# A change to a kernel

A Trainium2 kernel in Tile for eight cores. Each change is traced through the code before it is run; then its result is given, and at the end why.

## The inputs

From the reference program:

~~~python
kernel_name = 'mk_prb_d2_jaxref_r8_de883c'
~~~

The reference program's inputs, by name, type and shape, before any split over the cores:

~~~text
L0_attn_x: bfloat16 [32, 256, 128]
L0_attn_Wq: bfloat16 [128, 128]
L0_attn_bq: bfloat16 [128]
L0_attn_Wk: bfloat16 [128, 128]
L0_attn_bk: bfloat16 [128]
L0_attn_Wv: bfloat16 [128, 128]
L0_attn_bv: bfloat16 [128]
L0_attn_Wo: bfloat16 [128, 128]
L0_attn_bo: bfloat16 [128]
L0_ffn_gate_w: bfloat16 [8, 128]
L0_ffn_gate_b: bfloat16 [8]
L0_ffn_w1: bfloat16 [8, 512, 128]
L0_ffn_b1: bfloat16 [8, 512]
L0_ffn_w2: bfloat16 [8, 128, 512]
L0_ffn_b2: bfloat16 [8, 128]
L1_attn_W_qkv: bfloat16 [128, 384]
L1_attn_b_qkv: bfloat16 [384]
L1_attn_ln_w: bfloat16 [128]
L1_attn_ln_b: bfloat16 [128]
L1_ffn_shared_w1: bfloat16 [512, 128]
L1_ffn_shared_w2: bfloat16 [128, 512]
L1_ffn_experts_w1: bfloat16 [8, 512, 128]
L1_ffn_experts_w2: bfloat16 [8, 128, 512]
L1_ffn_gate_w: bfloat16 [8, 128]
~~~

## The kernel

This version passes the check below.

~~~python
import contextlib
import numpy as np
import concourse.bass as bass
from concourse import mybir
BF = mybir.dt.bfloat16
HF = mybir.dt.float16
F32 = mybir.dt.float32
ALU = mybir.AluOpType
ACT = mybir.ActivationFunctionType
AX = mybir.AxisListType
RG = [list(range(8))]
ALL = ("core_a", "core_b", "hbm")
CAP = 64
def input_shard_spec():
    return {
        "L0_attn_x": (None, ALL, None),
        "L0_ffn_w1": (ALL, None, None),
        "L0_ffn_w2": (ALL, None, None),
        "L1_ffn_experts_w1": (ALL, None, None),
        "L1_ffn_experts_w2": (ALL, None, None),
    }
def _consts():
    p = np.arange(128)
    m8 = ((p[:, None] % 64) // 8 == np.arange(8)[None])
    m4 = ((p[:, None] % 32) // 8 == np.arange(4)[None])
    cf = np.concatenate([m8, m4, (p[:, None] % 64) + 1], axis=1).astype(np.float32)
    ident = np.eye(128)
    upper = p[:, None] < p[None]
    iota = np.broadcast_to(np.arange(1, CAP + 1)[None], (128, CAP))
    ch = np.concatenate([ident, upper, iota], axis=1).astype(np.float16)
    k, q = p[:, None], p[None]
    same = (k // 32 == q // 32)
    own = (same & (k % 32 <= q % 32)) / 64.0
    halo = (same & (k % 32 > q % 32)) / 64.0
    hb = np.stack([halo * (c > 0) for c in range(8)])
    return cf, ch, own.astype(np.float32), hb.astype(np.float32)
def kernel(tc, ins, outs):
    nc = tc.nc
    V, S, G, T, D = nc.vector, nc.scalar, nc.gpsimd, nc.tensor, nc.sync
    full = lambda t: t[tuple(slice(None) for _ in t.shape)]
    ins = {k: full(v) for k, v in ins.items()}
    out = full(outs[0])
    cf_np, ch_np, own_np, halo_np = _consts()
    cf_d = nc.inline_tensor(cf_np, name="cf_tab")
    ch_d = nc.inline_tensor(ch_np, name="ch_tab")
    own_d = nc.inline_tensor(own_np, name="own_tab")
    halo_d = nc.inline_tensor(halo_np, name="halo_tab")
    st = contextlib.ExitStack()
    with st:
        sb = st.enter_context(tc.sbuf_pool(name="sb", bufs=1))
        wk = st.enter_context(tc.sbuf_pool(name="wk", bufs=2))
        ps = st.enter_context(tc.psum_pool(name="ps", bufs=2))
        dr = st.enter_context(tc.tile_pool(name="dr", bufs=1, space=bass.MemoryType.DRAM))
        def pst(shape, dt=F32, tag="mm"):
            return ps.tile(shape, dt, name="pt", tag=tag, bufs={"mm": 3, "sc": 2, "d": 1}[tag])
        epst = sb.tile([128, 1], F32, name="epst")
        V.memset(epst[:], 1e-5)
        warm = sb.tile([128, 1], F32, name="warm")
        S.activation(out=warm[:], in_=epst[:], func=ACT.Sqrt, bias=epst[:])
        x_sb = sb.tile([128, 8, 128], BF, name="x_sb")
        xv = ins["L0_attn_x"].flatten_outer_dims().rearrange("(p j) d -> p j d", j=8)
        D.dma_start(out=x_sb[:, 0:4, :], in_=xv[:, 0:4, :])
        S.dma_start(out=x_sb[:, 4:8, :], in_=xv[:, 4:8, :])
        ch = sb.tile([128, 256 + CAP], HF, name="ch")
        D.dma_start(out=ch[:], in_=ch_d[:, :])
        cf = sb.tile([128, 13], F32, name="cf")
        S.dma_start(out=cf[:], in_=cf_d[:, :])
        wnat = sb.tile([128, 4, 128], BF, name="wnat", tag="wnat")
        for i, n in ((1, "Wk"), (2, "Wv"), (0, "Wq"), (3, "Wo")):
            D.dma_start(out=wnat[:, i, :], in_=ins["L0_attn_" + n])
        bqk = sb.tile([128, 4], BF, name="bqk")
        D.dma_start(out=bqk[:, 1:2], in_=ins["L0_attn_bk"].unsqueeze(1))
        D.dma_start(out=bqk[:, 0:1], in_=ins["L0_attn_bq"].unsqueeze(1))
        rows = sb.tile([128, 5, 128], BF, name="rows")
        def bcast(q, dst, src):
            q.dma_start(out=dst, in_=src.unsqueeze(0).broadcast_to([128, src.shape[0]]))
        bcast(D, rows[:, 0, :], ins["L0_attn_bv"])
        wl = sb.tile([128, 24, 128], BF, name="wl", tag="wl")
        S.dma_start(out=wl[:, 0:4, :], in_=ins["L0_ffn_w1"].rearrange("e (n p) d -> p (e n) d", p=128))
        S.dma_start(out=wl[:, 4:8, :], in_=ins["L0_ffn_w2"].rearrange("e d (n p) -> d (e n) p", p=128))
        gnat = sb.tile([16, 128], BF, name="gnat")
        D.dma_start(out=gnat[0:8, :], in_=ins["L0_ffn_gate_w"])
        D.dma_start(out=gnat[8:16, :], in_=ins["L1_ffn_gate_w"])
        gb = sb.tile([128, 8], BF, name="gb")
        bcast(D, gb[:], ins["L0_ffn_gate_b"])
        b1n = sb.tile([32, 128], BF, name="b1n")
        D.dma_start(out=b1n[:], in_=ins["L0_ffn_b1"].rearrange("e (n p) -> (e n) p", p=128))
        b2p = sb.tile([128, 1024], BF, name="b2p")
        bcast(D, b2p[:], ins["L0_ffn_b2"].flatten())
        bcast(D, rows[:, 1, :], ins["L0_attn_bo"])
        bcast(D, rows[:, 2, :], ins["L1_attn_b_qkv"][256:384])
        bcast(D, rows[:, 3, :], ins["L1_attn_ln_w"])
        bcast(D, rows[:, 4, :], ins["L1_attn_ln_b"])
        D.dma_start(out=wl[:, 8:12, :], in_=ins["L1_ffn_experts_w1"].rearrange("e (n p) d -> p (e n) d", p=128))
        D.dma_start(out=wl[:, 12:16, :], in_=ins["L1_ffn_experts_w2"].rearrange("e d (n p) -> d (e n) p", p=128))
        D.dma_start(out=wl[:, 16:20, :], in_=ins["L1_ffn_shared_w1"].rearrange("(n p) d -> p n d", p=128))
        D.dma_start(out=wl[:, 20:24, :], in_=ins["L1_ffn_shared_w2"].rearrange("d (n p) -> d n p", p=128))
        pid = D.partition_id()
        wqkv = sb.tile([128, 384], BF, name="wqkv")
        D.dma_start(out=wqkv[:], in_=ins["L1_attn_W_qkv"])
        D.dma_start(out=bqk[:, 2:4], in_=ins["L1_attn_b_qkv"][0:256].rearrange("(n p) -> p n", p=128), allow_slow_non_contiguous=True)
        masks = sb.tile([128, 2, 128], F32, name="masks")
        D.dma_start(out=masks[:, 0, :], in_=own_d[:, :])
        D.dma_start(out=masks[:, 1, :], in_=halo_d[bass.ds(pid, 1), :, :].flatten_outer_dims())
        idh = ch[:, 0:128]
        upp = ch[:, 128:256]
        iot = ch[:, 256:256 + CAP]
        m8 = cf[:, 0:8]
        m4 = cf[:, 8:12]
        sl1 = cf[:, 12:13]
        idb = sb.tile([128, 128], BF, name="idb")
        V.tensor_copy(out=idb[:], in_=idh)
        oneh = sb.tile([128, 128], HF, name="oneh")
        G.memset(oneh[:], 1.0)
        oneb = sb.tile([128, 128], BF, name="oneb")
        G.memset(oneb[:], 1.0)
        class Norm:
            def __init__(self, src):
                self.src = src
                self.xn = sb.tile([128, 8, 128], HF, name="xn", tag="xn")
                self.xT = sb.tile([128, 1024], HF, name="xT", tag="xT")
                self.mv, self.rs, self.pt = {}, {}, {}
            def stats(self, h):
                stt = wk.tile([128, 4, 6], F32, name="stt", tag="stt")
                mv = self.mv[h] = wk.tile([128, 4, 2], F32, name="mv", tag="mv")
                for i in range(4):
                    V.bn_stats(out=stt[:, i, :], in_=self.src[:, 4 * h + i, :])
                for i in range(4):
                    V.bn_aggr(out=mv[:, i, :], in_=stt[:, i, :])
            def rstd(self, h):
                rs = self.rs[h] = wk.tile([128, 4], F32, name="rs", tag="rs")
                S.activation(out=rs[:], in_=self.mv[h][:, :, 1], func=ACT.Sqrt, bias=epst[:])
                V.reciprocal(out=rs[:], in_=rs[:])
            def apply(self, h, pool=()):
                pt = self.pt[h] = pst([128, 4, 128], HF)
                for i in range(4):
                    j = 4 * h + i
                    (G if i in pool else V).tensor_scalar(out=self.xn[:, j, :], in0=self.src[:, j, :], scalar1=self.mv[h][:, i, 0:1], scalar2=self.rs[h][:, i:i + 1], op0=ALU.subtract, op1=ALU.mult)
                for i in range(4):
                    T.transpose(out=pt[:, i, :], in_=self.xn[:, 4 * h + i, :], identity=idh)
            def evac(self, h, eng):
                dst = self.xT[:].rearrange("d (p j) -> d p j", j=8)[:, :, 4 * h:4 * h + 4]
                src = self.pt[h][:].rearrange("d j p -> d p j")
                if eng is S:
                    S.copy(out=dst, in_=src)
                else:
                    V.tensor_copy(out=dst, in_=src)
        wT = sb.tile([128, 4, 128], BF, name="wT")
        for i in (1, 2, 0, 3):
            pt = pst([128, 128], BF)
            T.transpose(out=pt[:], in_=wnat[:, i, :], identity=idb[:])
            S.copy(out=wT[:, i, :], in_=pt[:])
        wo4 = sb.tile([128, 4, 128], BF, name="wo4")
        for i in range(4):
            G.tensor_scalar(out=wo4[:, i, :], in0=wT[:, 3, :], scalar1=m4[:, i:i + 1], scalar2=None, op0=ALU.mult)
        bf32 = sb.tile([128, 4], F32, name="bf32")
        V.tensor_copy(out=bf32[:, 0:2], in_=bqk[:, 0:2])
        n0 = Norm(x_sb)
        n0.stats(0)
        n0.rstd(0)
        n0.stats(1)
        n0.rstd(1)
        n0.apply(0)
        n0.evac(0, S)
        n0.apply(1)
        n0.evac(1, V)
        xn0, xT0 = n0.xn, n0.xT
        kall = sb.tile([128, 8, 1024], HF, name="kall", tag="E11")
        w0all = sb.tile([128, 8, 1024], BF, name="w0all", tag="w0")
        vall_d = dr.tile([8, 128, 1024], HF, name="vall_d")
        w1_d = dr.tile([8, 128, 1024], BF, name="w1_d")
        kvd = dr.tile([8, 128, 2048], HF, name="kvd")
        od = [dr.tile([8, 128, 512], BF, name=f"od{c}") for c in range(2)]
        cc = st.enter_context(tc.collective(replica_groups=RG, shared_outs=[kall[:], w0all[:], vall_d[:], w1_d[:], kvd[:], od[0][:], od[1][:]], sems=7))
        sems = list(cc.sems)
        def gather(out_ap, in_ap, pat):
            sem = sems.pop(0)
            inc = cc.remote_dma_broadcast_einops(out_ap, in_ap, remote_sem=sem, repeat=pat)
            cc.wait_inc(sem, inc, acquire=[out_ap])
        SB_, DR_ = "R p f -> S p R f", "R p f -> S R p f"
        ET = mybir.EngineType
        st.enter_context(tc.manual_schedule(engines={ET.PE, ET.Activation, ET.DVE, ET.Pool}))
        kT = sb.tile([128, 1024], HF, name="kT", tag="kT")
        for h in range(2):
            hs = slice(h * 512, (h + 1) * 512)
            pt = pst([128, 512])
            T.matmul(out=pt[:], lhsT=wT[:, 1, :], rhs=xT0[:, hs], start=True, stop=True)
            if h == 0:
                S.activation(out=kT[:, hs], in_=pt[:], func=ACT.Identity, bias=bf32[:, 1:2])
            else:
                V.tensor_scalar(out=kT[:, hs], in0=pt[:], scalar1=bf32[:, 1:2], scalar2=None, op0=ALU.add)
        gather(kall[:], kT[:], SB_)
        wtl = sb.tile([128, 24, 128], BF, name="wtl")
        def wt_transpose(h, eng):
            pt = pst([128, 512], BF)
            for i in range(4):
                T.transpose(out=pt[:, i * 128:(i + 1) * 128], in_=wl[:, 4 * h + i, :], identity=idb[:])
            dst = wtl[:, 4 * h:4 * h + 4, :].rearrange("p n d -> p (n d)")
            if eng is S:
                S.copy(out=dst, in_=pt[:])
            else:
                V.tensor_copy(out=dst, in_=pt[:])
        wt_transpose(0, S)
        wt_transpose(1, V)
        gather(w0all[:], wtl[:, 0:8, :].rearrange("p n d -> p (n d)"), SB_)
        qT = sb.tile([128, 1024], HF, name="qT", tag="qT")
        for h in range(2):
            hs = slice(h * 512, (h + 1) * 512)
            pt = pst([128, 512])
            T.matmul(out=pt[:], lhsT=wT[:, 0, :], rhs=xT0[:, hs], start=True, stop=True)
            S.activation(out=qT[:, hs], in_=pt[:], func=ACT.Identity, bias=bf32[:, 0:1])
        vt = sb.tile([128, 8, 128], HF, name="vt", tag="vt")
        for h in range(2):
            pt = pst([128, 512])
            for i in range(4):
                T.matmul(out=pt[:, i * 128:(i + 1) * 128], lhsT=xT0[:, (4 * h + i) * 128:(4 * h + i + 1) * 128], rhs=wT[:, 2, :], start=True, stop=True)
            V.tensor_tensor(out=vt[:, 4 * h:4 * h + 4, :], in0=pt[:].rearrange("p (i d) -> p i d", d=128), in1=rows[:, 0:1, :].broadcast_to([128, 4, 128]), op=ALU.add)
        gather(vall_d[:], vt[:].rearrange("p n d -> p (n d)"), DR_)
        gT = sb.tile([128, 16], HF, name="gT")
        pt = pst([128, 16], BF)
        T.transpose(out=pt[:], in_=gnat[:], identity=idb[0:16, 0:16])
        V.tensor_copy(out=gT[:], in_=pt[:])
        b1T = sb.tile([128, 32], F32, name="b1T")
        pt = pst([128, 32], BF)
        T.transpose(out=pt[:], in_=b1n[:], identity=idb[0:32, 0:32])
        V.tensor_copy(out=b1T[:], in_=pt[:])
        qbd = sb.tile([128, 32, 2, 8, 16], HF, name="qbd", tag="qbd")
        qv = qT[:].rearrange("p (b s q j) -> p b s q j", s=4, q=2, j=4)
        for qh in range(2):
            for j in range(8):
                V.tensor_scalar(out=qbd[:, :, qh, j, :].rearrange("p b (s j) -> p b s j", j=4), in0=qv[:, :, :, qh, :], scalar1=m8[:, j:j + 1], scalar2=None, op0=ALU.mult)
        for h in range(2, 6):
            wt_transpose(h, S)
        gather(w1_d[:], wtl[:, 8:16, :].rearrange("p n d -> p (n d)"), DR_)
        def gate_logits(xT, col):
            pt = pst([128, 64])
            xTs = xT[:].rearrange("d (p j) -> d j p", j=8)
            for j in range(8):
                T.matmul(out=pt[:, j * 8:(j + 1) * 8], lhsT=xTs[:, j, :], rhs=gT[:, col:col + 8], start=True, stop=True)
            return pt
        def rank(selh, gsz, name):
            pt = pst([128, 8, 8])
            T.matmul(out=pt[:].rearrange("p j e -> p (j e)"), lhsT=upp, rhs=selh[:].rearrange("p j e -> p (j e)"), start=True, stop=(gsz == 1))
            if gsz == 2:
                sv = selh[:].rearrange("p (a t) e -> p a t e", t=2)
                pv = pt[:].rearrange("p (a t) e -> p a t e", t=2)
                T.matmul(out=pv[:, :, 1, :], lhsT=oneh[:], rhs=sv[:, :, 0, :], start=False, stop=True)
            pe = sb.tile([128, 2, 8, 8], HF, name="pe_" + name, tag="pe")
            V.scalar_tensor_tensor(out=pe[:, 0, :, :], in0=pt[:], scalar=1.0, in1=selh[:], op0=ALU.add, op1=ALU.mult)
            return pe
        def rows_t(pe, ng, name):
            tp = pst([64, 2, 128], HF)
            ts = sb.tile([64, 2, 128], HF, name="ts_" + name, tag="ts")
            for k in range(ng):
                T.transpose(out=tp[:, k, :], in_=pe[:, k, :, :].rearrange("p j e -> p (j e)"), identity=idh)
            V.tensor_copy(out=ts[:, 0:ng, :], in_=tp[:, 0:ng, :])
            return ts
        def rows_bcast(ts, ng, gsz, dst, name):
            rd = dr.tile([ng, 8, 8, 128], HF, name="rd_" + name)
            for k in range(ng):
                D.dma_start(out=rd[k], in_=ts[:, k, :])
                for h in range(2):
                    src = rd[k].rearrange("(a h t) e c -> h a t e c", h=2, t=gsz)[h]
                    D.dma_start(out=dst[k][64 * h:64 * h + 64, :], in_=src.flatten().unsqueeze(0).broadcast_to([64, 4096]) if False else
                                src.rearrange("a t e c -> a (t e c)").unsqueeze(0).broadcast_to([64, 8 // (2 * gsz), gsz * 1024]))
        pt = gate_logits(xT0, 0)
        lg = sb.tile([128, 8, 8], F32, name="lg")
        V.tensor_tensor(out=lg[:], in0=pt[:].rearrange("p (i e) -> p i e", e=8), in1=gb[:].unsqueeze(1).broadcast_to([128, 8, 8]), op=ALU.add)
        mx = sb.tile([128, 8], F32, name="mx")
        V.tensor_reduce(out=mx[:], in_=lg[:], axis=AX.X, op=ALU.max)
        sel0 = sb.tile([128, 8, 8], HF, name="sel0")
        V.tensor_tensor(out=sel0[:], in0=lg[:], in1=mx[:].unsqueeze(2).broadcast_to([128, 8, 8]), op=ALU.is_equal)
        pe0 = rank(sel0, 2, "l0")
        ts0 = rows_t(pe0, 1, "l0")
        pb0 = sb.tile([128, 4096], HF, name="pb0", tag="pb0")
        rows_bcast(ts0, 1, 2, [pb0], "l0")
        kre = sb.tile([128, 32, 256], HF, name="kre", tag="kre")
        for c in range(4):
            V.tensor_copy(out=kre[:, 8 * c:8 * c + 8, :].rearrange("p b (r s) -> p b r s", s=32),
                          in_=kall[:].rearrange("p r (b s) -> p b r s", s=32)[:, 8 * c:8 * c + 8, :, :])
        vall = sb.tile([128, 2, 4, 1024], HF, name="vall", tag="vall")
        for R in range(8):
            D.dma_start(out=vall[32 * (R % 4):32 * (R % 4) + 32, R // 4, :, :], in_=vall_d[R].rearrange("(b4 s) f -> s b4 f", s=32))
        vv = vall[:].rearrange("p k b4 (i d) -> p k b4 i d", d=128)
        x1 = sb.tile([128, 8, 128], F32, name="x1")
        def l0_dispatch(r):
            P0 = sb.tile([128, 8, 8, CAP], HF, name="P0", tag="P0")
            xp0 = sb.tile([128, 8, 4, CAP], HF, name="xp0", tag="xp0")
            pe = pe0
            if r:
                pe = sb.tile([128, 2, 8, 8], HF, name="per", tag="per")
                V.tensor_scalar(out=pe[:, 0], in0=pe0[:, 0], scalar1=float(-CAP * r), scalar2=None, op0=ALU.add)
            def build(j):
                V.tensor_tensor(out=P0[:, j, :, :], in0=iot.unsqueeze(1).broadcast_to([128, 8, CAP]),
                                in1=pe[:, 0, j, :].unsqueeze(2).broadcast_to([128, 8, CAP]), op=ALU.is_equal)
            def one(a):
                pt = pst([128, 512])
                for t in range(2):
                    j = 2 * a + t
                    T.matmul(out=pt[:], lhsT=xn0[:, j, :], rhs=P0[:, j, :, :].rearrange("p e s -> p (e s)"), start=(t == 0), stop=(t == 1))
                V.tensor_copy(out=xp0[:, :, a, :], in_=pt[:].rearrange("d (e s) -> d e s", s=CAP))
            return xp0, build, one
        def l0_steps(xp0, r):
            y0 = sb.tile([128, 8, 2, 128], HF, name="y0", tag="wl")
            steps = []
            st_ = {}
            def up(e, hp_):
                def mm():
                    pt = st_[e, hp_] = pst([128, 2, 256])
                    for k in range(2):
                        hb = 2 * hp_ + k
                        T.matmul(out=pt[:, k, :], lhsT=w0all[:, e, hb * 128:(hb + 1) * 128], rhs=xp0[:, e, :, :].rearrange("d a s -> d (a s)"), start=True, stop=True)
                def ev():
                    if hp_ == 0:
                        st_[e] = wk.tile([128, 4, 256], BF, name="h0", tag="h0")
                    h0, pt = st_[e], st_[e, hp_]
                    for k in range(2):
                        hb = 2 * hp_ + k
                        bb = b1T[:, e * 4 + hb:e * 4 + hb + 1]
                        if hp_ == 0:
                            S.activation(out=h0[:, hb, :], in_=pt[:, k, :], func=ACT.Relu, bias=bb)
                        else:
                            V.tensor_scalar(out=h0[:, hb, :], in0=pt[:, k, :], scalar1=bb, scalar2=0.0, op0=ALU.add, op1=ALU.max)
                return mm, ev
            def down(e):
                def mm():
                    h0 = st_[e]
                    pt = st_[e, 2] = pst([128, 2, 128])
                    for a in range(2):
                        for hb in range(4):
                            T.matmul(out=pt[:, a, :], lhsT=h0[:, hb, a * 128:(a + 1) * 128], rhs=w0all[:, e, 512 + hb * 128:512 + (hb + 1) * 128], start=(hb == 0), stop=(hb == 3))
                def ev():
                    V.tensor_tensor(out=y0[:, e, :, :], in0=st_[e, 2][:], in1=b2p[:, e * 128:(e + 1) * 128].unsqueeze(1).broadcast_to([128, 2, 128]), op=ALU.add)
                return mm, ev
            for e in range(8):
                steps += [up(e, 0), up(e, 1)]
                if e:
                    steps.append(down(e - 1))
            steps.append(down(7))
            def mask():
                st_["PT"] = sb.tile([128, 4096], HF, name="PT0", tag="P0")
                V.tensor_scalar(out=st_["PT"][:], in0=pb0[:], scalar1=float(-CAP * r), scalar2=sl1, op0=ALU.add, op1=ALU.is_equal)
            def comb(a):
                def mm():
                    PTv = st_["PT"][:].rearrange("p (a t e c) -> p a t e c", a=2, t=2, e=8)
                    pp = st_["c", a] = pst([128, 2, 512], tag="sc")
                    for t in range(2):
                        for e in range(8):
                            for h in range(2):
                                T.matmul(out=pp[:, h, t * 128:t * 128 + 128], lhsT=PTv[64 * h:64 * h + 64, a, t, e, :], rhs=y0[64 * h:64 * h + 64, e, a, :], start=(e == 0), stop=(e == 7))
                def ev():
                    V.tensor_tensor(out=x1[:, 4 * a:4 * a + 4, :].rearrange("p (h t) d -> p h (t d)", h=2), in0=st_["c", a][:, :, 0:256],
                                    in1=x1[:, 4 * a:4 * a + 4, :].rearrange("p (h t) d -> p h (t d)", h=2), op=ALU.add)
                return mm, ev
            return steps, mask, [comb(0), comb(1)]
        E = [sb.tile([128, 32, 256], BF, name=f"E{c}", tag=f"E{c // 2}{c % 2}") for c in range(4)]
        hT = sb.tile([128, 4, 2, 512], HF, name="hT")
        R_sb = sb.tile([128, 4, 256], BF, name="R_sb")
        sps, dpt, hps = {}, {}, {}
        def scores(n):
            qh, kh, bq = n // 16, n // 8 % 2, n % 8
            sp = sps[n] = pst([128, 2, 4, 128], tag="sc")
            for b4 in range(4):
                b = 4 * bq + b4
                for g in range(2):
                    T.matmul(out=sp[:, g, b4, :], lhsT=kre[64 * g:64 * g + 64, b, 128 * kh:128 * kh + 128],
                             rhs=qbd[64 * g:64 * g + 64, b, qh, :, :].rearrange("p h q -> p (h q)"), start=True, stop=True)
        def expo(n):
            c, bq = n // 8, n % 8
            Ec = E[c]
            S.activation(out=Ec[:, 4 * bq:4 * bq + 4, :].rearrange("p b (g c) -> p g b c", g=2), in_=sps.pop(n)[:], func=ACT.Exp)
            if n % 8 != 7:
                sm2 = wk.tile([128, 2, 256], BF, name="sm2", tag="sm2", bufs=3)
                G.tensor_tensor(out=sm2[:], in0=Ec[:, 4 * bq:4 * bq + 2, :], in1=Ec[:, 4 * bq + 2:4 * bq + 4, :], op=ALU.add)
                sps[-n - 1] = sm2
        def dsum(n):
            c, bq = n // 8, n % 8
            if bq == 0:
                dpt[c] = pst([128, 256], tag="d")
            if n % 8 != 7:
                sm2 = sps.pop(-n - 1)
                src = [sm2[:, t, :] for t in range(2)]
            else:
                src = [E[c][:, 4 * bq + t, :] for t in range(4)]
            for t, m in enumerate(src):
                T.matmul(out=dpt[c][:], lhsT=idb[:], rhs=m, start=(bq == 0 and t == 0), stop=(bq == 7 and t == len(src) - 1))
        def recip(c):
            dcl = sb.tile([128, 256], F32, name="dcl", tag="wnat")
            V.tensor_scalar(out=dcl[:], in0=dpt[c][:], scalar1=1e-20, scalar2=1e30, op0=ALU.max, op1=ALU.min)
            V.reciprocal(out=dcl[:], in_=dcl[:])
            V.tensor_copy(out=R_sb[:, c, :], in_=dcl[:])
        def mul(c, q, eng=None):
            (eng or V).tensor_tensor(out=E[c][:, 4 * q:4 * q + 4, :].bitcast(HF), in0=E[c][:, 4 * q:4 * q + 4, :],
                                     in1=R_sb[:, c:c + 1, :].broadcast_to([128, 4, 256]), op=ALU.mult)
        def av(qh, q, eng):
            if q % 2 == 0:
                hps[qh] = pst([128, 8, 64])
            hp = hps[qh]
            for b4 in range(4):
                b = 4 * q + b4
                for kh in range(2):
                    for g in range(4):
                        T.matmul(out=hp[32 * g:32 * g + 32, b % 8, :], lhsT=vv[:, kh, b4, q, 32 * g:32 * g + 32],
                                 rhs=E[2 * qh + kh][:, b, 64 * g:64 * g + 64].bitcast(HF), start=(kh == 0), stop=(kh == 1), tile_position=(0, 32 * g))
            if q % 2:
                dst = hT[:, :, qh, :].rearrange("p h (b q) -> p h b q", q=16)[:, :, 4 * q - 4:4 * q + 4, :]
                src = hp[:].rearrange("p b (h q) -> p h b q", q=16)
                if eng is S:
                    S.copy(out=dst, in_=src)
                else:
                    V.tensor_copy(out=dst, in_=src)
        wops = {}
        def wo(qh):
            pt = wops[qh] = pst([128, 4, 128])
            for i in range(4):
                for hh in range(4):
                    T.matmul(out=pt[:, i, :], lhsT=hT[:, hh, qh, :].rearrange("k (p j) -> k j p", j=4)[:, i, :], rhs=wo4[:, hh, :], start=(hh == 0), stop=(hh == 3))
        def wo_add(qh):
            V.tensor_tensor(out=x1[:, 4 * qh:4 * qh + 4, :], in0=wops[qh][:], in1=x1[:, 4 * qh:4 * qh + 4, :], op=ALU.add)
        xp0, p0_build, p0_apply = l0_dispatch(0)
        steps, mask0, combs = l0_steps(xp0, 0)
        n1 = Norm(x1)
        scores(0)
        for j in range(4):
            p0_build(j)
        pend = None
        for n in range(32):
            if n < 31:
                scores(n + 1)
            expo(n)
            if pend:
                pend()
                pend = None
            if n > 1:
                dsum(n - 2)
            if n % 8 == 1 and n > 8:
                recip(n // 8 - 1)
            if n >= 10:
                c, q = (n - 10) // 8, (n - 10) % 8
                mul(c, q)
                if c == 1 and q:
                    av(0, q - 1, V)
                if c == 2 and q == 0:
                    av(0, 7, V)
            if n < 4:
                p0_build(4 + n)
            if 3 <= n < 7:
                p0_apply(n - 3)
            if n == 7:
                G.tensor_tensor(out=x1[:], in0=x_sb[:], in1=rows[:, 1:2, :].broadcast_to([128, 8, 128]), op=ALU.add)
                V.tensor_copy(out=bf32[:, 2:4], in_=bqk[:, 2:4])
            if n == 28:
                mask0()
            if n >= 8 and steps:
                mm, pend = steps.pop(0)
                mm()
        pend()
        S.activation(out=warm[:], in_=warm[:], func=ACT.Sqrt, bias=epst[:])
        dsum(30)
        dsum(31)
        assert not steps
        combs[0][0]()
        wo(0)
        recip(3)
        mul(2, 6)
        mul(2, 7)
        for q in range(8):
            mul(3, q, G if q in (3, 6) else V)
        for q in range(8):
            av(1, q, S)
            if q == 1:
                combs[1][0]()
        combs[0][1]()
        wo_add(0)
        n1.stats(0)
        combs[1][1]()
        wo(1)
        wo_add(1)
        n1.stats(1)
        n1.rstd(0)
        n1.rstd(1)
        n1.apply(0)
        n1.evac(0, S)
        n1.apply(1)
        n1.evac(1, S)
        S.activation(out=warm[:], in_=warm[:], func=ACT.Silu)
        w1all = sb.tile([128, 8, 1024], BF, name="w1all", tag="w0")
        D.dma_start(out=w1all[:], in_=w1_d[:].rearrange("r p f -> p r f"))
        xn1, xT1 = n1.xn, n1.xT
        kv1 = sb.tile([128, 2, 1024], HF, name="kv1", tag="vall")
        q1 = sb.tile([128, 1024], HF, name="q1", tag="qT")
        def proj(w, dst, h):
            hs = slice(h * 512, (h + 1) * 512)
            pt = pst([128, 512])
            T.matmul(out=pt[:], lhsT=wqkv[:, w * 128:(w + 1) * 128], rhs=xT1[:, hs], start=True, stop=True)
            S.activation(out=dst, in_=pt[:], func=ACT.Identity, bias=bf32[:, 2 + w:3 + w])
        def vproj(h):
            hs = slice(h * 512, (h + 1) * 512)
            pt = pst([128, 512])
            for i in range(4):
                T.matmul(out=pt[:, i * 128:(i + 1) * 128], lhsT=xT1[:, (4 * h + i) * 128:(4 * h + i + 1) * 128], rhs=wqkv[:, 256:384], start=True, stop=True)
            V.tensor_tensor(out=kv1[:, 1, hs].rearrange("p (i d) -> p i d", d=128), in0=pt[:].rearrange("p (i d) -> p i d", d=128), in1=rows[:, 2:3, :].broadcast_to([128, 4, 128]), op=ALU.add)
        hal = sb.tile([128, 2, 1024], HF, name="hal", tag="qbd")
        def kv_send():
            gather(kvd[:], kv1[:].rearrange("p n d -> p (n d)"), DR_)
            D.dma_start(out=hal[:].rearrange("p n d -> p (n d)"), in_=kvd[bass.ds((pid + 7) % 8, 1), :, :].flatten_outer_dims())
        pt = gate_logits(xT1, 8)
        lg2 = sb.tile([128, 8, 8], F32, name="lg2")
        V.tensor_copy(out=lg2[:].rearrange("p i e -> p (i e)"), in_=pt[:])
        proj(1, kv1[:, 0, 0:512], 0)
        proj(1, kv1[:, 0, 512:1024], 1)
        mx8 = sb.tile([128, 8, 8], F32, name="mx8")
        for i in range(8):
            V.max(out=mx8[:, i, :], in_=lg2[:, i, :])
        sel1 = sb.tile([128, 8, 8], HF, name="sel1")
        V.tensor_tensor(out=sel1[:], in0=lg2[:], in1=mx8[:, :, 1:2].broadcast_to([128, 8, 8]), op=ALU.is_ge)
        vproj(0)
        vproj(1)
        kv_send()
        d12 = sb.tile([128, 8], F32, name="d12")
        V.tensor_tensor(out=d12[:], in0=mx8[:, :, 0], in1=mx8[:, :, 1], op=ALU.add)
        gt = sb.tile([128, 8, 8], F32, name="gt")
        V.tensor_scalar(out=gt[:], in0=lg2[:], scalar1=2.0, scalar2=None, op0=ALU.mult)
        V.tensor_tensor(out=gt[:], in0=gt[:], in1=d12[:].unsqueeze(2).broadcast_to([128, 8, 8]), op=ALU.subtract)
        S.activation(out=gt[:], in_=gt[:], func=ACT.Tanh, scale=0.5)
        pe1 = rank(sel1, 1, "l1")
        Bt = [sb.tile([128, 8192], HF, name=f"B{k}", tag=f"E{k // 2}{k % 2}") for k in range(4)]
        pb1, gb1 = Bt[0][:, 0:4096], Bt[0][:, 4096:8192]
        PT1 = Bt[1][:, 0:4096]
        y1 = Bt[1][:, 4096:8192].rearrange("p (e a d) -> p e a d", e=8, a=4)
        P1 = Bt[2][:, 0:4096].rearrange("p (j e s) -> p j e s", j=8, e=8)
        xp1 = Bt[2][:, 4096:8192].rearrange("p (e a s) -> p e a s", e=8, a=8)
        hs_ = Bt[3][:, 0:4096].bitcast(BF).rearrange("p (n t) -> p n t", n=4)
        x2 = Bt[3][:, 4096:6144].bitcast(F32).rearrange("p (j d) -> p j d", j=8)
        an = Bt[3][:, 6144:8192].bitcast(F32).rearrange("p (j d) -> p j d", j=8)
        def l1_dispatch(r, between=None):
            pe = pe1
            if r:
                pe = sb.tile([128, 2, 8, 8], HF, name="per", tag="per")
                V.tensor_scalar(out=pe[:, 0], in0=pe1[:, 0], scalar1=float(-CAP * r), scalar2=None, op0=ALU.add)
            def build(j):
                V.tensor_tensor(out=P1[:, j, :, :], in0=iot.unsqueeze(1).broadcast_to([128, 8, CAP]),
                                in1=pe[:, 0, j, :].unsqueeze(2).broadcast_to([128, 8, CAP]), op=ALU.is_equal)
            build(0)
            build(1)
            for j in range(8):
                if j < 6:
                    build(j + 2)
                pt = pst([128, 512])
                T.matmul(out=pt[:], lhsT=xn1[:, j, :], rhs=P1[:, j, :, :].rearrange("p e s -> p (e s)"), start=True, stop=True)
                if j % 2:
                    S.copy(out=xp1[:, :, j, :], in_=pt[:].rearrange("d (e s) -> d e s", s=CAP))
                else:
                    V.tensor_copy(out=xp1[:, :, j, :], in_=pt[:].rearrange("d (e s) -> d e s", s=CAP))
                if between:
                    between(j)
        h1t = sb.tile([128, 2, 4, 512], BF, name="h1t", tag="kre")
        def l1_up(e):
            h1 = h1t[:, e % 2]
            for hp_ in range(2):
                pp = pst([128, 2, 512], tag="sc")
                for k in range(2):
                    hb = 2 * hp_ + k
                    T.matmul(out=pp[:, k, :], lhsT=w1all[:, e, hb * 128:(hb + 1) * 128], rhs=xp1[:, e, :, :].rearrange("d a s -> d (a s)"), start=True, stop=True)
                S.activation(out=h1[:, 2 * hp_:2 * hp_ + 2, :], in_=pp[:], func=ACT.Silu)
        def l1_down(e):
            h1 = h1t[:, e % 2]
            pt = pst([128, 4, 128])
            for a in range(4):
                for hb in range(4):
                    T.matmul(out=pt[:, a, :], lhsT=h1[:, hb, a * 128:(a + 1) * 128], rhs=w1all[:, e, 512 + hb * 128:512 + (hb + 1) * 128], start=(hb == 0), stop=(hb == 3))
            V.tensor_copy(out=y1[:, e, :, :], in_=pt[:])
        def l1_mask(r):
            V.tensor_scalar(out=PT1, in0=pb1, scalar1=float(-CAP * r), scalar2=sl1, op0=ALU.add, op1=ALU.is_equal)
            for a in range(4):
                G.tensor_tensor(out=PT1[:, 1024 * a:1024 * a + 1024], in0=PT1[:, 1024 * a:1024 * a + 1024], in1=gb1[:, 1024 * a:1024 * a + 1024], op=ALU.mult)
        def l1_combine(a, dst):
            PTw = PT1.rearrange("p (a e c) -> p a e c", a=4, e=8)
            pp = [pst([128, 128]) for h in range(2)]
            for e in range(8):
                for h in range(2):
                    T.matmul(out=pp[h][:], lhsT=PTw[64 * h:64 * h + 64, a, e, :], rhs=y1[64 * h:64 * h + 64, e, a, :], start=(e == 0), stop=(e == 7))
            for h in range(2):
                V.tensor_tensor(out=dst[:, 2 * a + h, :], in0=pp[h][:], in1=x2[:, 2 * a + h, :], op=ALU.add)
        def shared_up(hb):
            pp = pst([128, 1024], tag="sc")
            for n in range(2):
                T.matmul(out=pp[:, n * 512:(n + 1) * 512], lhsT=wtl[:, 16 + hb, :], rhs=xT1[:, n * 512:(n + 1) * 512], start=True, stop=True)
            S.activation(out=hs_[:, hb, :], in_=pp[:], func=ACT.Silu)
        def shared_down(h):
            pt = pst([128, 4, 128])
            for i in range(4):
                for hb in range(4):
                    T.matmul(out=pt[:, i, :], lhsT=hs_[:, hb, :].rearrange("k (p j) -> k j p", j=8)[:, 4 * h + i, :], rhs=wtl[:, 20 + hb, :], start=(hb == 0), stop=(hb == 3))
            V.tensor_tensor(out=x2[:, 4 * h:4 * h + 4, :], in0=pt[:], in1=x1[:, 4 * h:4 * h + 4, :], op=ALU.add)
            G.tensor_tensor(out=x2[:, 4 * h:4 * h + 4, :], in0=x2[:, 4 * h:4 * h + 4, :], in1=rows[:, 4:5, :].broadcast_to([128, 4, 128]), op=ALU.add)
        def between(j):
            if j == 0:
                V.tensor_scalar(out=gt[:], in0=gt[:], scalar1=0.5, scalar2=0.5, op0=ALU.mult, op1=ALU.add)
                V.tensor_tensor(out=pe1[:, 1, :, :], in0=gt[:], in1=sel1[:], op=ALU.mult)
                rows_bcast(rows_t(pe1, 2, "l1"), 2, 1, [pb1, gb1], "l1")
        proj(0, q1[:, 0:512], 0)
        proj(0, q1[:, 512:1024], 1)
        for hb in range(4):
            shared_up(hb)
        l1_dispatch(0, between)
        mhalf = sb.tile([128, 4], F32, name="mhalf")
        G.memset(mhalf[:], -0.5)
        def l1_core():
            aT = sb.tile([128, 1024], HF, name="aT", tag="kT")
            for i4 in range(2):
                op = pst([128, 4, 128])
                for i2 in range(2):
                    sp = pst([128, 2, 2, 128])
                    for ii in range(2):
                        i = 4 * i4 + 2 * i2 + ii
                        sl = slice(i * 128, (i + 1) * 128)
                        T.matmul(out=sp[:, ii, 0, :], lhsT=kv1[:, 0, sl], rhs=q1[:, sl], start=True, stop=True)
                        T.matmul(out=sp[:, ii, 1, :], lhsT=hal[:, 0, sl], rhs=q1[:, sl], start=True, stop=True)
                    sm = wk.tile([128, 2, 2, 128], HF, name="sm", tag="sm")
                    V.tensor_tensor(out=sm[:], in0=sp[:], in1=masks[:].unsqueeze(1).broadcast_to([128, 2, 2, 128]), op=ALU.mult)
                    for ii in range(2):
                        i = 4 * i4 + 2 * i2 + ii
                        sl = slice(i * 128, (i + 1) * 128)
                        T.matmul(out=op[:, 2 * i2 + ii, :], lhsT=kv1[:, 1, sl], rhs=sm[:, ii, 0, :], start=True, stop=False)
                        T.matmul(out=op[:, 2 * i2 + ii, :], lhsT=hal[:, 1, sl], rhs=sm[:, ii, 1, :], start=False, stop=True)
                V.tensor_copy(out=aT[:, 512 * i4:512 * i4 + 512].rearrange("d (i t) -> d i t", t=128), in_=op[:])
            ao = sb.tile([128, 8, 128], HF, name="ao", tag="vt")
            for h in range(2):
                pt = pst([128, 4, 128], HF)
                for i in range(4):
                    T.transpose(out=pt[:, i, :], in_=aT[:].rearrange("d (p j) -> d j p", j=8)[:, 4 * h + i, :], identity=idh)
                S.copy(out=ao[:, 4 * h:4 * h + 4, :], in_=pt[:])
                stt = wk.tile([128, 4, 6], F32, name="stt", tag="stt")
                mv = wk.tile([128, 4, 2], F32, name="mv", tag="mv")
                for i in range(4):
                    V.bn_stats(out=stt[:, i, :], in_=ao[:, 4 * h + i, :])
                    V.bn_aggr(out=mv[:, i, :], in_=stt[:, i, :])
                rs = wk.tile([128, 4], F32, name="rs", tag="rs")
                G.tensor_scalar(out=rs[:], in0=mv[:, :, 1], scalar1=1e-5, scalar2=None, op0=ALU.add)
                G.tensor_tensor(out=rs[:], in0=rs[:], in1=mhalf[:], op=ALU.pow)
                for i in range(4):
                    j = 4 * h + i
                    V.tensor_scalar(out=an[:, j, :], in0=ao[:, j, :], scalar1=mv[:, i, 0:1], scalar2=rs[:, i:i + 1], op0=ALU.subtract, op1=ALU.mult)
                hs4 = slice(4 * h, 4 * h + 4)
                G.tensor_tensor(out=an[:, hs4, :], in0=an[:, hs4, :], in1=rows[:, 3:4, :].broadcast_to([128, 4, 128]), op=ALU.mult)
                G.tensor_tensor(out=x2[:, hs4, :], in0=an[:, hs4, :], in1=x2[:, hs4, :], op=ALU.add)
        l1_up(0)
        for e in range(8):
            if e < 7:
                l1_up(e + 1)
            if e == 1:
                shared_down(0)
                shared_down(1)
            if e == 3:
                l1_mask(0)
            if e == 6:
                l1_core()
            l1_down(e)
        ob = [sb.tile([128, 4, 128], BF, name=f"ob{c}", tag=("xn", "xT")[c]) for c in range(2)]
        class _OB:
            def __getitem__(self, k):
                return ob[k[1] // 4][:, k[1] % 4, :]
        ov = out.rearrange("b (r s8 j) d -> r b s8 j d", s8=4, j=8)
        for c in range(2):
            for a in range(2):
                l1_combine(2 * c + a, _OB())
            gather(od[c][:], ob[c][:].rearrange("p n d -> p (n d)"), DR_)
            for R in range(8):
                (D if R % 2 else S).dma_start(out=ov[R][:, :, 4 * c:4 * c + 4, :], in_=od[c][R].rearrange("(b s8) (j d) -> b s8 j d", s8=4, d=128))
~~~

## The check

Each version is built for the chip and then run in the instruction-level simulator with its race detector on. The run must end, and the outputs must be finite and agree with the reference within bounds. A version can fail by a data race, a semaphore race, a deadlock, NaN or inf, wrong values, a read of memory that it has not written, or a refusal by the build. The simulator fills memory that was never written with NaN and refuses most reads of bytes that still belong to an earlier tile. Tile gives a tile its slot at its first write; tiles of one tag take their slots in the order in which the code first writes them, while other ready work may be reordered; a deadlock over slots is found when the kernel is built.

## Change 1, to the kernel above

~~~diff
--- before.py
+++ after.py
@@ -264,11 +264,11 @@
                     D.dma_start(out=dst[k][64 * h:64 * h + 64, :], in_=src.flatten().unsqueeze(0).broadcast_to([64, 4096]) if False else
                                 src.rearrange("a t e c -> a (t e c)").unsqueeze(0).broadcast_to([64, 8 // (2 * gsz), gsz * 1024]))
         pt = gate_logits(xT0, 0)
-        lg = sb.tile([128, 8, 8], F32, name="lg")
+        lg = sb.tile([128, 8, 8], F32, name="lg", tag="lg")
         V.tensor_tensor(out=lg[:], in0=pt[:].rearrange("p (i e) -> p i e", e=8), in1=gb[:].unsqueeze(1).broadcast_to([128, 8, 8]), op=ALU.add)
         mx = sb.tile([128, 8], F32, name="mx")
         V.tensor_reduce(out=mx[:], in_=lg[:], axis=AX.X, op=ALU.max)
-        sel0 = sb.tile([128, 8, 8], HF, name="sel0")
+        sel0 = sb.tile([128, 8, 8], HF, name="sel0", tag="sel")
         V.tensor_tensor(out=sel0[:], in0=lg[:], in1=mx[:].unsqueeze(2).broadcast_to([128, 8, 8]), op=ALU.is_equal)
         pe0 = rank(sel0, 2, "l0")
         ts0 = rows_t(pe0, 1, "l0")
@@ -283,9 +283,11 @@
             D.dma_start(out=vall[32 * (R % 4):32 * (R % 4) + 32, R // 4, :, :], in_=vall_d[R].rearrange("(b4 s) f -> s b4 f", s=32))
         vv = vall[:].rearrange("p k b4 (i d) -> p k b4 i d", d=128)
         x1 = sb.tile([128, 8, 128], F32, name="x1")
+        P0t = sb.tile([128, 4096], HF, name="P0t")
+        xp0 = sb.tile([128, 8, 4, CAP], HF, name="xp0")
+        y0 = sb.tile([128, 8, 2, 128], HF, name="y0", tag="wl")
         def l0_dispatch(r):
-            P0 = sb.tile([128, 8, 8, CAP], HF, name="P0", tag="P0")
-            xp0 = sb.tile([128, 8, 4, CAP], HF, name="xp0", tag="xp0")
+            P0 = P0t[:].rearrange("p (j e s) -> p j e s", j=8, e=8)
             pe = pe0
             if r:
                 pe = sb.tile([128, 2, 8, 8], HF, name="per", tag="per")
@@ -299,9 +301,8 @@
                     j = 2 * a + t
                     T.matmul(out=pt[:], lhsT=xn0[:, j, :], rhs=P0[:, j, :, :].rearrange("p e s -> p (e s)"), start=(t == 0), stop=(t == 1))
                 V.tensor_copy(out=xp0[:, :, a, :], in_=pt[:].rearrange("d (e s) -> d e s", s=CAP))
-            return xp0, build, one
-        def l0_steps(xp0, r):
-            y0 = sb.tile([128, 8, 2, 128], HF, name="y0", tag="wl")
+            return build, one
+        def l0_steps(r):
             steps = []
             st_ = {}
             def up(e, hp_):
@@ -338,11 +339,10 @@
                     steps.append(down(e - 1))
             steps.append(down(7))
             def mask():
-                st_["PT"] = sb.tile([128, 4096], HF, name="PT0", tag="P0")
-                V.tensor_scalar(out=st_["PT"][:], in0=pb0[:], scalar1=float(-CAP * r), scalar2=sl1, op0=ALU.add, op1=ALU.is_equal)
+                V.tensor_scalar(out=P0t[:], in0=pb0[:], scalar1=float(-CAP * r), scalar2=sl1, op0=ALU.add, op1=ALU.is_equal)
             def comb(a):
                 def mm():
-                    PTv = st_["PT"][:].rearrange("p (a t e c) -> p a t e c", a=2, t=2, e=8)
+                    PTv = P0t[:].rearrange("p (a t e c) -> p a t e c", a=2, t=2, e=8)
                     pp = st_["c", a] = pst([128, 2, 512], tag="sc")
                     for t in range(2):
                         for e in range(8):
@@ -386,9 +386,9 @@
                 T.matmul(out=dpt[c][:], lhsT=idb[:], rhs=m, start=(bq == 0 and t == 0), stop=(bq == 7 and t == len(src) - 1))
         def recip(c):
             dcl = sb.tile([128, 256], F32, name="dcl", tag="wnat")
-            V.tensor_scalar(out=dcl[:], in0=dpt[c][:], scalar1=1e-20, scalar2=1e30, op0=ALU.max, op1=ALU.min)
+            V.tensor_scalar(out=dcl[:], in0=dpt[c][:], scalar1=1e-20, scalar2=None, op0=ALU.max, op1=ALU.max, accum_out=rng[:, c:c + 1])
             V.reciprocal(out=dcl[:], in_=dcl[:])
-            V.tensor_copy(out=R_sb[:, c, :], in_=dcl[:])
+            V.tensor_scalar(out=R_sb[:, c, :], in0=dcl[:], scalar1=1e-30, scalar2=None, op0=ALU.max, op1=ALU.max, accum_out=rng[:, 4 + c:5 + c])
         def mul(c, q, eng=None):
             (eng or V).tensor_tensor(out=E[c][:, 4 * q:4 * q + 4, :].bitcast(HF), in0=E[c][:, 4 * q:4 * q + 4, :],
                                      in1=R_sb[:, c:c + 1, :].broadcast_to([128, 4, 256]), op=ALU.mult)
@@ -417,8 +417,65 @@
                     T.matmul(out=pt[:, i, :], lhsT=hT[:, hh, qh, :].rearrange("k (p j) -> k j p", j=4)[:, i, :], rhs=wo4[:, hh, :], start=(hh == 0), stop=(hh == 3))
         def wo_add(qh):
             V.tensor_tensor(out=x1[:, 4 * qh:4 * qh + 4, :], in0=wops[qh][:], in1=x1[:, 4 * qh:4 * qh + 4, :], op=ALU.add)
-        xp0, p0_build, p0_apply = l0_dispatch(0)
-        steps, mask0, combs = l0_steps(xp0, 0)
+        rng = sb.tile([128, 9], F32, name="rng")
+        flg = sb.tile([128, 9], HF, name="flg")
+        V.tensor_reduce(out=rng[:, 8:9], in_=pe0[:, 0], axis=AX.XY, op=ALU.max)
+        def flag(src, n, name):
+            pt = pst([1, n])
+            T.matmul(out=pt[:], lhsT=oneh[:, 0:1], rhs=src, start=True, stop=True)
+            fi = sb.tile([1, 1], mybir.dt.int32, name=name)
+            fs = sb.tile([1, 1], F32, name=name + "s")
+            V.tensor_reduce(out=fs[:], in_=pt[:], axis=AX.X, op=ALU.add)
+            V.tensor_copy(out=fi[:], in_=fs[:])
+            return nc.values_load(fi[0:1, 0:1], min_val=0, max_val=4096)
+        def l0_flag():
+            V.tensor_scalar(out=flg[:, 0:4], in0=rng[:, 0:4], scalar1=1e30, scalar2=None, op0=ALU.is_gt)
+            V.tensor_scalar(out=flg[:, 4:8], in0=rng[:, 4:8], scalar1=0.99e20, scalar2=None, op0=ALU.is_gt)
+            V.tensor_scalar(out=flg[:, 8:9], in0=rng[:, 8:9], scalar1=CAP + 0.5, scalar2=None, op0=ALU.is_gt)
+            return flag(flg[:], 9, "fi0")
+        def l0_safe(combs):
+            G.tensor_tensor(out=x1[:], in0=x_sb[:], in1=rows[:, 1:2, :].broadcast_to([128, 8, 128]), op=ALU.add)
+            for c in range(4):
+                mxv = R_sb[:, c, :].rearrange("p (g c) -> p g c", g=2)
+                for n in range(8 * c, 8 * c + 8):
+                    scores(n)
+                    sp = sps.pop(n)
+                    for b4 in range(4):
+                        if n % 8 == 0 and b4 == 0:
+                            V.tensor_copy(out=mxv, in_=sp[:, :, 0, :])
+                        else:
+                            V.tensor_tensor(out=mxv, in0=sp[:, :, b4, :], in1=mxv, op=ALU.max)
+                for n in range(8 * c, 8 * c + 8):
+                    scores(n)
+                    V.tensor_tensor(out=sps[n][:], in0=sps[n][:], in1=mxv.unsqueeze(2).broadcast_to([128, 2, 4, 128]), op=ALU.subtract)
+                    expo(n)
+                    dsum(n)
+                recip(c)
+                for q in range(8):
+                    mul(c, q)
+            for qh in range(2):
+                for q in range(8):
+                    av(qh, q, S)
+            for r in range(4):
+                if r:
+                    build, one = l0_dispatch(r)
+                    for j in range(8):
+                        build(j)
+                    for a in range(4):
+                        one(a)
+                    steps, mask, combs = l0_steps(r)
+                    for mm, ev in steps:
+                        mm()
+                        ev()
+                    mask()
+                for mm, ev in combs:
+                    mm()
+                    ev()
+            for qh in range(2):
+                wo(qh)
+                wo_add(qh)
+        p0_build, p0_apply = l0_dispatch(0)
+        steps, mask0, combs = l0_steps(0)
         n1 = Norm(x1)
         scores(0)
         for j in range(4):
@@ -472,10 +529,12 @@
                 combs[1][0]()
         combs[0][1]()
         wo_add(0)
-        n1.stats(0)
         combs[1][1]()
         wo(1)
         wo_add(1)
+        with tc.If(l0_flag() > 0):
+            l0_safe(combs)
+        n1.stats(0)
         n1.stats(1)
         n1.rstd(0)
         n1.rstd(1)
@@ -505,14 +564,14 @@
             gather(kvd[:], kv1[:].rearrange("p n d -> p (n d)"), DR_)
             D.dma_start(out=hal[:].rearrange("p n d -> p (n d)"), in_=kvd[bass.ds((pid + 7) % 8, 1), :, :].flatten_outer_dims())
         pt = gate_logits(xT1, 8)
-        lg2 = sb.tile([128, 8, 8], F32, name="lg2")
+        lg2 = sb.tile([128, 8, 8], F32, name="lg2", tag="lg")
         V.tensor_copy(out=lg2[:].rearrange("p i e -> p (i e)"), in_=pt[:])
         proj(1, kv1[:, 0, 0:512], 0)
         proj(1, kv1[:, 0, 512:1024], 1)
         mx8 = sb.tile([128, 8, 8], F32, name="mx8")
         for i in range(8):
             V.max(out=mx8[:, i, :], in_=lg2[:, i, :])
-        sel1 = sb.tile([128, 8, 8], HF, name="sel1")
+        sel1 = sb.tile([128, 8, 8], HF, name="sel1", tag="sel")
         V.tensor_tensor(out=sel1[:], in0=lg2[:], in1=mx8[:, :, 1:2].broadcast_to([128, 8, 8]), op=ALU.is_ge)
         vproj(0)
         vproj(1)
@@ -524,6 +583,9 @@
         V.tensor_tensor(out=gt[:], in0=gt[:], in1=d12[:].unsqueeze(2).broadcast_to([128, 8, 8]), op=ALU.subtract)
         S.activation(out=gt[:], in_=gt[:], func=ACT.Tanh, scale=0.5)
         pe1 = rank(sel1, 1, "l1")
+        of1 = sb.tile([128, 2], HF, name="of1")
+        V.tensor_reduce(out=of1[:, 0:1], in_=pe1[:, 0], axis=AX.XY, op=ALU.max)
+        V.tensor_scalar(out=of1[:, 1:2], in0=of1[:, 0:1], scalar1=CAP + 0.5, scalar2=None, op0=ALU.is_gt)
         Bt = [sb.tile([128, 8192], HF, name=f"B{k}", tag=f"E{k // 2}{k % 2}") for k in range(4)]
         pb1, gb1 = Bt[0][:, 0:4096], Bt[0][:, 4096:8192]
         PT1 = Bt[1][:, 0:4096]
@@ -657,6 +719,14 @@
             if e == 6:
                 l1_core()
             l1_down(e)
+        with tc.If(flag(of1[:, 1:2], 1, "fi1") > 0):
+            for a in range(4):
+                l1_combine(a, x2)
+            l1_dispatch(1)
+            for e in range(8):
+                l1_up(e)
+                l1_down(e)
+            l1_mask(1)
         ob = [sb.tile([128, 4, 128], BF, name=f"ob{c}", tag=("xn", "xT")[c]) for c in range(2)]
         class _OB:
             def __getitem__(self, k):
~~~

### Trace

1. The diff, hunk by hunk.
 - `lg`/`lg2` share tag "lg"; `sel0`/`sel1` share tag "sel".
 - `P0t`, `xp0` and `y0` (tag "wl") are hoisted. `P0` becomes a view of `P0t`, and the mask is written into `P0t`.
 - `recip` drops the upper clamp and adds `accum_out` into columns c and 4+c of `rng`.
 - New: `rng`, `flg`, `flag`, `l0_flag`, `l0_safe`.
 - `n1.stats(0)` moves behind `wo_add(1)` and a `tc.If`.
 - New `of1` [128,2] HF, and a second `tc.If` after the L1 expert loop.

2. Shared tags: does `lg2` evict a live `lg`? `lg` is last read by the `is_equal` that makes `sel0`. `lg2` is first written after n1. `sel0` is last read in `rank(sel0, 2, "l0")`, by two matmuls and one DVE op, all before `sel1`. `sel1` is last read in `between(0)`, and nothing later takes the tag. These readers are recorded, so the release waits for them. Closed.

3. `P0t`: is it overwritten before its last reader? `p0_build` writes j=0..3 before the loop and j=4..7 at n=0..3. `p0_apply` reads at n=3..6, with a=3 reading j=6,7 at n=6. `mask0` writes the whole tile at n=28. It used to be a new tile in the same slot; now it is a WAR dependency on one tile. `combs` read the mask afterwards. The sizes match: 8*8*64 = 4096. `y0` first writes the "wl" slot at the first `down` evacuation; the last reader of `wl` is `wt_transpose(5)`, much earlier. Closed.

4. Is every column of `rng` written before `l0_flag`? Its definition stands before the main loop. `recip(c)` runs at n=9, 17 and 25 for c=0,1,2, and `recip(3)` follows the loop. These give columns 0..3 and 4..7, and `V.tensor_reduce(out=rng[:, 8:9], in_=pe0[:, 0]...)` gives column 8. `rank` writes `pe0[:, 0]` in full. The three `flg` writes cover 0:4, 4:8 and 8:9. No NaN fill is read.

5. Does `recip` give the same numbers? Before: clamp to [1e-20, 1e30], reciprocal, copy to bf16. Now: lower clamp, reciprocal, then max with 1e-30. For denominators inside the range both give the same value. The `op1=ALU.max` with `scalar2=None` names the reduction for the accumulator, which is fp32. The input is one PSUM operand and the outputs are in SBUF, as the engine permits. The Trainium skill counts an op with an accumulator output as two instructions; Tile orders the later readers of `rng`.

6. `flag`: the matmul has lhsT [128,1], rhs [128,9] and output [1,9] fp32, one bank. The DVE reduces it to `fs` and copies it to int32 `fi`. The sum is at most 128*9 = 1152, below 4096. Every byte of `fi` is written before `values_load`. GpSimd is kept off the PSUM tile. Both calls use distinct names.

7. SBUF was nearly full, so it is summed in bytes per partition with 32-byte padding. Inputs and constants, `epst` through `bf32`, with "xn", "xT", `wT` and `wo4`: 22,624. The four E tags 65,536 and "w0" 16,384 give 104,544. `kT`, `wtl`, `qT`, `vt` 12,288: 116,832. `gT`, `b1T` 160 and "qbd" 16,384: 133,376. "pe" 256 and "ts" 512: 134,144. "lg", `mx`, "sel" 416: 134,560. `pb0` 8,192, "kre" and "vall" 32,768: 175,520. `x1` 4,096, `P0t` 8,192, `xp0` 4,096: 191,904. `hT` 8,192 and `R_sb` 2,048: 202,144. `mx8`, `d12`, `gt`, `mhalf` 576: 202,720. New "per" 256, `rng` 64, and `flg`, `of1` and four flag tiles at 32 each: 203,232. The wk pool: stt 192, mv 64, rs 64, h0 4,096, sm2 3,072, sm 2,048, in all 9,536. Total 212,768. The Trainium skill's SBUF page leaves about 208 KiB, 212,992 bytes. It fits by a narrow margin. Without the shared "lg" and "sel" it would be 213,152 and would not.

8. Are the operands of `l0_safe` alive at the first If? `kre` passes to `h1t`, "qbd" to `hal`, "vall" to `kv1`, "w0" to `w1all`, and "xn"/"xT" to n1's tiles. All those successors are first written after the If: `n1.apply(0)` follows it, and `Norm(x1)` only names the tiles. `E[c]` lasts until `Bt`, and `pe0` until `pe1`. `P0t` still holds the r=0 mask, so `combs` for r=0 are right. For r=1..3 `per` is written, then `P0t`, `xp0`, `y0` and the mask.

9. PSUM inside it: "sc" has two slots of two banks, "mm" three banks and "d" one, the full eight. `scores(n)` is consumed before two newer ones are requested, `expo` pops, and `dsum` follows at once. Can the build find a slot cycle? In the second pass, `scores`, the subtraction, `expo` and `dsum` run one after another, so none. The subtraction has one PSUM input; `mxv` lies in SBUF.

10. Moved `n1.stats(0)`: `wk` tags "stt" and "mv" have two buffers, and the order remains stats 0, stats 1, rstd 0, rstd 1. It reads `x1` after both adds and both combines. Closed.

11. Second If. `l1_combine(a, x2)` adds round 0 into `x2` after `l1_core` has written it. `l1_dispatch(1)` reads `xn1`; "xn" passes to `ob` only after the If. `w1all`, `pb1` and `gb1` are live. Afterwards the final combine reads either round. The If holds no gather, so cores that take different branches still issue the same collectives.

12. Are the branches taken? The preceding version handles only ranks up to 64 and passes, so the flags are expected to be zero. If L0 were taken, `x1` is rebuilt from `x_sb` and the results remain consistent. The column maximum in `mxv` is over b, the same axis that `dsum` sums.

13. Forecast: a pass. The riskiest new access is the read of `xn0`, `kre` and `w0all` in a branch late in their lives, closed by the If standing before `n1.stats(0)` and `n1.apply(0)`. Residual risk is a build refusal over the narrow margin or over the accumulator forms and register load, whose rules the printed lines do not show.

Verdict before the run: it passes the check (chance of passing: 73 in 100).

### Result

The version passed the check.

## Why change 1 passed

A near version deadlocked:

~~~text
concourse.bass_interp.DeadlockException: Deadlock detected!
Tile P0_3293 (needed by I-3297, InstTensorTensor from kernel.py::294) is waiting for a slot of tag 'P0' (without tag= or offset=, a tile's tag is its name) of pool 'sb' (bufs=1); all of that tag's slots are held by PT0_1268.
If the tiles on a line above must be live at the same time, raise bufs= for their tag or give some of them another tag.
Core 0, ins I-3298, InstTensorTensor from kernel.py::294 deadlocked waiting for instruction I-3297, InstTensorTensor from kernel.py::294 to start in instruction I-3298
[cut]
~~~

From that version to this one (the hunks that bear on the fault; 2 others are left out):

~~~diff
--- before.py
+++ after.py
@@ -284,7 +284,9 @@
         vv = vall[:].rearrange("p k b4 (i d) -> p k b4 i d", d=128)
         x1 = sb.tile([128, 8, 128], F32, name="x1")
+        P0t = sb.tile([128, 4096], HF, name="P0t")
+        xp0 = sb.tile([128, 8, 4, CAP], HF, name="xp0")
+        y0 = sb.tile([128, 8, 2, 128], HF, name="y0", tag="wl")
         def l0_dispatch(r):
-            P0 = sb.tile([128, 8, 8, CAP], HF, name="P0", tag="P0")
-            xp0 = sb.tile([128, 8, 4, CAP], HF, name="xp0", tag="xp0")
+            P0 = P0t[:].rearrange("p (j e s) -> p j e s", j=8, e=8)
             pe = pe0
             if r:
@@ -339,9 +340,8 @@
             steps.append(down(7))
             def mask():
-                st_["PT"] = sb.tile([128, 4096], HF, name="PT0", tag="P0")
-                V.tensor_scalar(out=st_["PT"][:], in0=pb0[:], scalar1=float(-CAP * r), scalar2=sl1, op0=ALU.add, op1=ALU.is_equal)
+                V.tensor_scalar(out=P0t[:], in0=pb0[:], scalar1=float(-CAP * r), scalar2=sl1, op0=ALU.add, op1=ALU.is_equal)
             def comb(a):
                 def mm():
-                    PTv = st_["PT"][:].rearrange("p (a t e c) -> p a t e c", a=2, t=2, e=8)
+                    PTv = P0t[:].rearrange("p (a t e c) -> p a t e c", a=2, t=2, e=8)
                     pp = st_["c", a] = pst([128, 2, 512], tag="sc")
                     for t in range(2):
@@ -459,10 +459,10 @@
             for r in range(4):
                 if r:
-                    xp0, build, one = l0_dispatch(r)
+                    build, one = l0_dispatch(r)
                     for j in range(8):
                         build(j)
                     for a in range(4):
                         one(a)
-                    steps, mask, combs = l0_steps(xp0, r)
+                    steps, mask, combs = l0_steps(r)
                     for mm, ev in steps:
                         mm()
~~~

The likeliest place to break was the slot of `P0` inside the new `tc.If`. After it has rebuilt the attention, `l0_safe(combs)` runs the r = 0 combines, which still read the mask written before the If. It then calls `l0_dispatch(r)` for r = 1 to 3, which needs the 8,192-byte buffer again.

In the near version that buffer was two tiles of one tag with bufs=1: `P0` and `PT0`. The message names the pair: `P0_3293`, needed by I-3297, a tensor_tensor (likely `build(0)` of r = 1), waits for the slot held by `PT0_1268`, likely the r = 0 mask. That mask was opened outside the arm and is read inside it. Its slot was not given back before the arm's request; likely a release of an outer tile cannot fall in the middle of an arm. The message states the hold, not that reason.

Here `P0t = sb.tile([128, 4096], HF, name="P0t")` stands before the If. `P0` is a view of it and the mask writes `P0t[:]`, so every later round is a rewrite ordered by ordinary dependencies, with no slot to win. `xp0` and `y0` are hoisted likewise. The deciding fact, the held slot, comes from the message. The near version deadlocked in the build, so nothing of it could reach a chip.

The trace in hindsight. The space sum of step 7 recounts to 212,768 of about 212,800 bytes, a narrow fit, and 213,152 without the shared tags.

Step 3 comes nearest to the decision ("now it is a WAR dependency on one tile"), and step 8 sees that `P0t` still holds the r = 0 mask. Neither asks what a second tile of that tag would do inside the arm. Step 9 tests slot cycles in PSUM only, and step 13 names other reads as the riskiest.

Step 12 rests on a guess: it argues from ranks, while eight of the nine flag columns test denominators and reciprocals. The result settles the build doubts of step 13: space, accumulator forms and register load. Whether either arm was entered is not printed, so the pass does not show that a taken arm gives right values.

To carry over. When an If arm reads a tile opened before it and then asks for a new tile of the same single-buffered tag, check who frees the slot; rewriting one tile opened outside the arm asks for none.
